# A change to a kernel

A Trainium2 kernel in raw Bass. Each change is traced through the code before it is run; then its result is given, and at the end why.

## The kernel

This version passes the check below. Parts that the changes do not touch are left out, as marked.

~~~python
from contextlib import ExitStack
import numpy as np
import concourse.bass as bass
from concourse import mybir
F32 = mybir.dt.float32
BF16 = mybir.dt.bfloat16
ALU = mybir.AluOpType
ACT = mybir.ActivationFunctionType
AX = mybir.AxisListType
P = 128
D = 128
S = 64
HEADS = 16
DH = 64
HD = 8
# ... lines 16 to 18 left out
FCH = [(0, 128), (128, 128), (256, 96)]
GROUP = 4
QMAX = 127.0
MAGIC = 12582912.0
# ... lines 23 to 26 left out
CONSTS = {}
def constants():
    cols, at = [], 0
# ... lines 30 to 57 left out
    return np.concatenate(cols, axis=1)
constants()
CW = sum(w for _, _, w in CONSTS.values())
def after(eng, sem, t, back=0, per=1):
    if isinstance(t, int) and t - back < 0:
        return
    eng.wait_ge(sem, (t - back + 1) * per)
def gate(k, eng):
    eng.sem_inc(k["gates"], 1)
# ... lines 67 to 70 left out
def skewed(eng, n, pieces, unroll=2):
    deepest = max(lag for lag, _ in pieces)
    start = min(-(-(deepest + 4) // unroll) * unroll, n)
    def step(u, parity):
        for lag, piece in pieces:
            t = u - lag
            if not isinstance(t, int) or 0 <= t < n:
                piece(t, (parity - lag) % unroll)
    for u in range(start):
        step(u, u % unroll)
    if start < n:
        with eng.Fori(start // unroll, n // unroll) as i:
            for m in range(unroll):
                step(i * unroll + m, m)
    for u in range(n, n + deepest):
        step(u, u % unroll)
def tile_of(tensor, t):
    return tensor[:, t * D:(t + 1) * D] if isinstance(t, int) else tensor[:, bass.ds(t * D, D)]
# ... lines 89 to 94 left out
    at, rows, width = CONSTS[name]
    return k["constant"][0:rows, at:at + width]
def allocator(nc, ctx, prefix):
    def sb(name, shape, dt=F32):
        return ctx.enter_context(nc.sbuf_tensor(f"{prefix}_{name}", shape, dt))
    def ps(name, dt=F32):
        return ctx.enter_context(nc.psum_tensor(f"{prefix}_{name}", [P, 2048 // (4 if dt == F32 else 2)], dt))
    def sem(name):
        handle = ctx.enter_context(nc.semaphore(f"{prefix}_{name}"))
        USED.add(handle.num)
        return handle
# ... lines 106 to 110 left out
        def _(pool):
            numbers = sorted(USED)
            first = 0
            for n in range(1, len(numbers) + 1):
                if n == len(numbers) or numbers[n] != numbers[n - 1] + 1:
                    pool.sem_clear(range(numbers[first], numbers[n - 1] + 1))
                    first = n
# ... lines 118 to 123 left out
    sb, _, _ = allocator(k["nc"], res, "late")
# ... lines 125 to 136 left out
    for to, frm in parts:
        sp.dma_start(to, frm, allow_slow_non_contiguous=True).then_inc(loaded, 16)
# ... lines 139 to 141 left out
    sb, _, _ = allocator(nc, res, "w")
    k["constant"] = sb("constant", [P, CW])
    k["X"] = sb("x", [P, k["NT"] * D])
    k["H"] = sb("h", [P, k["NT"] * D])
# ... lines 146 to 175 left out
        sb, ps, sem = allocator(nc, ctx, "prep")
# ... lines 177 to 197 left out
        loaded, cleared, tposed, tcopied = sem("loaded"), sem("cleared"), sem("transposed"), sem("transposes_copied")
# ... lines 199 to 252 left out
            def _(sp):
                sp.dma_start(*loads[0]).then_inc(first_loaded, 16)
                for to, frm in loads[2::2]:
                    sp.dma_start(to, frm, allow_slow_non_contiguous=True).then_inc(loaded, 16)
                for c0 in range(0, k["NT"], 8):
                    n = min(8, k["NT"] - c0)
                    sp.dma_start(k["X"][:, c0 * D:(c0 + n) * D].rearrange("p (t d) -> p t d", d=D),
                                 dr["x"].rearrange("(t p) d -> p t d", p=P)[:, c0:c0 + n, :]).then_inc(x_loaded, 16)
                sp.wait_ge(loaded, 16 * (len(loads) - 2))
                sp.wait_ge(x_loaded, 16 * -(-k["NT"] // 8))
            @block.scalar
            def _(act):
                act.dma_start(*loads[1]).then_inc(first_loaded, 16)
                for to, frm in loads[3::2]:
                    act.dma_start(to, frm, allow_slow_non_contiguous=True).then_inc(loaded, 16)
            @block.gpsimd
            def _(pool):
                pool.memset(k["ones"][:, :], 1.0).then_inc(cleared, 1)
                pool.memset(k["neg_half"][:, :], -0.5).then_inc(cleared, 1)
                pool.memset(k["eps_ln"][:, :], EPS_LN).then_inc(cleared, 1)
                pool.memset(k["eps_rms"][:, :], EPS_RMS).then_inc(cleared, 1)
                pool.memset(k["eps_qk"][:, :], HD * EPS_RMS).then_inc(cleared, 1)
                pool.memset(fmax[:, :], 1.0).then_inc(cleared, 1)
                pool.memset(k["f_sg"][:, :], 0.0).then_inc(cleared, 1)
                pool.memset(k["f_su"][:, :], 0.0).then_inc(cleared, 1)
# ... lines 278 to 379 left out
    sb, ps, sem = allocator(nc, ctx, prefix + "n")
# ... lines 381 to 395 left out
    pool.tensor_tensor(norm["rstd"][:, s:s + 1], norm["ve"][:, s:s + 1], k["neg_half"][:, 0:1], ALU.pow).then_inc(norm["rstd_done"], 1)
# ... lines 397 to 401 left out
def wide_attention(k, cross):
    nc, NT, X = k["nc"], k["NT"], k["X"]
# ... lines 404 to 407 left out
    scale = float(DH) ** -0.5
    with ExitStack() as ctx:
        sb, ps, sem = allocator(nc, ctx, name)
# ... lines 411 to 433 left out
        q_psum, q_done, k_done, v_psum, v_done = sem("q_psum"), sem("q"), sem("k"), sem("v_psum"), sem("v")
# ... lines 435 to 437 left out
        y_psum, xb_done, x_done = sem("y_psum"), sem("x_plus_bias"), sem("x")
        with nc.Block() as block:
            if cross:
                @block.sync
                def _(sp):
                    def load(t, s):
                        after(sp, cT_psum, t, 2)
                        src = k["dram"]["ctx_1024"]
                        src = src[t * P:(t + 1) * P, :] if isinstance(t, int) else src[bass.ds(t * P, P), :]
                        sp.dma_start(cx[:, s, :], src).then_inc(ctx_in[s], 16)
                    skewed(sp, NT, [(0, load)])
            @block.tensor
            def _(pe):
# ... lines 451 to 509 left out
                def attend(t, s):
# ... lines 511 to 514 left out
                    for b in range(2):
                        after(pe, o_done, t, 1, per=2)
                        pe.wait_ge(p_done, t * 2 + b + 1)
                        if cross:
                            for n in range(8):
                                for e in range(2):
                                    last = pe.matmul(oo[b][e * 64:e * 64 + 64, n * S:(n + 1) * S], vz[:, s, b, n, e, :],
                                                     pt[:, s, b, n * S:(n + 1) * S], start=True, stop=True)
                        else:
                            last = pe.matmul(oo[b][:, :], vz[:, s, b, 0, :, :].rearrange("p a b -> p (a b)"),
                                             pt[:, s, b, :], start=True, stop=True)
                        last.then_inc(o_psum, 1)
                def output(t, s):
                    after(pe, o_done, t, per=2)
                    after(pe, x_done, t, 1)
                    for n in range(8):
                        last = pe.matmul(yy[:, 0:D], oT[:, s, n, :, :].rearrange("p a b -> p (a b)"), wo[:, n, :],
# ... lines 532 to 541 left out
            def _(act):
# ... lines 543 to 554 left out
                def keys(t, s):
                    after(act, s_psum, t, 2, per=2)
                    for b in range(2):
                        act.wait_ge(k_psum, t * 2 + b + 1)
                        for c in range(4):
                            ch = 4 * b + c
                            act.activation(kT[:, s, ch, :], pp[b][:, c * P:(c + 1) * P], ACT.Identity,
                                           bias=k["x_bk"][:, ch:ch + 1]).then_inc(k_done, 1)
# ... lines 563 to 578 left out
                def turned(t, s):
# ... lines 580 to 586 left out
                def exponent(t, s):
                    after(act, shifted, t, per=2)
                    act.activation(sc[:, s, :, :, :], sc[:, s, :, :, :], ACT.Exp,
                                   scale=scale if cross else 1.0).then_inc(exp_done, 1)
# ... lines 591 to 604 left out
            def _(dve):
                def measure(t, s):
                    norm_measure(k, norm, dve, tile_of(X, t), t, s)
                def apply(t, s):
                    norm_apply(norm, dve, tile_of(X, t), t, s)
                def queries(t, s):
                    after(dve, s_psum, t, 2, per=2)
                    for b in range(2):
                        dve.wait_ge(q_psum, t * 2 + b + 1)
                        for half in range(2):
                            r = slice(half * 64, half * 64 + 64)
                            for seq in range(2):
                                last = dve.tensor_tensor(qz[r, s, 4 * b:4 * b + 4, seq, half * 64:half * 64 + 64],
# ... lines 618 to 658 left out
            def _(pool):
                def rsqrt(t, s):
                    norm_rsqrt(k, norm, pool, t, s)
                def normalise(t, s):
                    after(pool, inv_done, t)
                    v = sc[:, s, :, :, :].rearrange("p b c j -> p (b c) j")
                    pool.tensor_tensor(v, v, bcast(rs[:, s, :], 2, S), ALU.mult).then_inc(prob_done, 1)
                skewed(pool, NT, [(0, rsqrt), (3, normalise)])
def narrow_cross_attention(k):
    nc, NT, X = k["nc"], k["NT"], k["X"]
    ident = const(k, "ident")
    heads = const(k, "head_of_row")
    scale = float(HD) ** -0.5
    VW = HD + 1
    with ExitStack() as ctx:
        sb, ps, sem = allocator(nc, ctx, "ca")
# ... lines 675 to 695 left out
        zeroed, one = sem("zeroed"), sem("ones")
        cT_psum, cT_done, q_psum, q_done, k_done, kz_done = (sem("cT_psum"), sem("cT"), sem("qk_psum"), sem("q"),
# ... lines 698 to 702 left out
        oT_psum, oT_done, y_psum, xb_done, x_done = (sem("outT_psum"), sem("outT"), sem("y_psum"),
                                                     sem("x_plus_bias"), sem("x"))
        with nc.Block() as block:
            @block.sync
            def _(sp):
                def load(t, s):
                    at = slice(t * P, (t + 1) * P) if isinstance(t, int) else bass.ds(t * P, P)
                    after(sp, cT_psum, t, 2)
                    sp.dma_start(cx[:, s, :], k["dram"]["ctx_1024"][at, :]).then_inc(ctx_in[s], 16)
                    after(sp, biased, t, 2, per=2)
                    sp.dma_start(mask[:, s, :], k["dram"]["mask"][at, :]).then_inc(mask_in[s], 16)
                skewed(sp, NT, [(0, load)])
            @block.tensor
            def _(pe):
                def turn(t, s):
# ... lines 718 to 721 left out
                    pe.transpose(misc[:, 0:P], norm["xn"][:, s, :], ident).then_inc(norm["xT_psum"], 1)
                    pe.transpose(misc[:, P:2 * P], cx[:, s, :], ident).then_inc(cT_psum, 1)
                def project(t, s):
                    after(pe, norm["xT_done"], t)
                    after(pe, cT_done, t)
                    after(pe, q_done, t, 1, per=4)
                    after(pe, k_done, t, 1, per=4)
                    for g in range(2):
                        pe.matmul(misc2[:, g * P:(g + 1) * P], k["c_wq"][:, g, :, :].rearrange("p a b -> p (a b)"), norm["xT"][:, s, :],
                                  start=True, stop=True)
                    for g in range(2):
                        last = pe.matmul(misc2[:, (2 + g) * P:(3 + g) * P], k["c_wk"][:, g, :, :].rearrange("p a b -> p (a b)"),
                                         cT[:, s, :], start=True, stop=True)
                    last.then_inc(q_psum, 1)
                def project_values(t, s):
                    pe.wait_ge(cT_done, min(t + 2, NT) if isinstance(t, int) else t + 2)
                    after(pe, v_done, t, 1, per=4)
                    pe.matmul(misc[:, 2 * P:3 * P], cT[:, s, :], k["c_wv"][:, :], start=True, stop=True).then_inc(v_psum, 1)
                def scores(t, s):
                    after(pe, q_done, t, per=4)
# ... lines 742 to 746 left out
                def turn_probs(t, s):
                    after(pe, exp_done, t)
                    for b in range(2):
                        after(pe, p_done, t, 1, per=2)
                        for n in range(4):
                            h = 8 * b + 2 * n
                            last = pe.transpose(pp[b][:, n * P:(n + 1) * P],
                                                sc[:, s, h:h + 2, :].rearrange("p a b -> p (a b)"), ident)
                        last.then_inc(p_psum, 1)
                def attend(t, s):
# ... lines 757 to 759 left out
                    for n in range(8):
                        for b in range(2):
                            r = slice(b * 64, b * 64 + 64)
                            last = pe.matmul(av[r, n * 2 * VW:(n + 1) * 2 * VW], pt[:, s, n, r],
                                             vz[:, s, n, b, :, :].rearrange("p e d -> p (e d)"), start=True, stop=True)
                    last.then_inc(a_psum, 1)
                def turn_out(t, s):
                    after(pe, o_done, t)
                    after(pe, x_done, t, 1)
                    pe.transpose(yy[:, 0:P], o[:, s, :, :].rearrange("p h d -> p (h d)"), ident).then_inc(oT_psum, 1)
                def output(t, s):
                    after(pe, oT_done, t)
                    pe.matmul(yy[:, P:2 * P], oT[:, s, :], k["c_wo"][:, :], start=True, stop=True).then_inc(y_psum, 1)
                pe.wait_ge(zeroed, 3)
                pe.wait_ge(one, 2)
                skewed(pe, NT, [(6, turn_out), (5, turn_probs), (6, output), (2, project), (3, project_values), (5, attend),
                                (3, scores), (1, turn)])
            @block.scalar
            def _(act):
                def turned(t, s):
                    after(act, cT_psum, t)
                    after(act, v_psum, t, 2)
                    act.activation(norm["xT"][:, s, :], misc[:, 0:P], ACT.Copy).then_inc(norm["xT_done"], 1)
                    act.activation(cT[:, s, :], misc[:, P:2 * P], ACT.Copy).then_inc(cT_done, 1)
                def values(t, s):
                    after(act, v_psum, t)
                    after(act, a_psum, t, 2)
                    for b in range(2):
                        for e in range(2):
                            act.activation(vz[e * 64:e * 64 + 64, s, :, b, e, 0:HD],
                                           misc[b * 64:b * 64 + 64, 2 * P:3 * P].rearrange("p (n e d) -> p n e d", n=8, e=2)[:, :, e, :],
                                           ACT.Copy).then_inc(v_done, 1)
# ... lines 792 to 794 left out
                def probsT(t, s):
                    after(act, a_psum, t, 2)
                    for b in range(2):
                        act.wait_ge(p_psum, t * 2 + b + 1)
                        act.activation(pt[:, s, 4 * b:4 * b + 4, :].rearrange("p a b -> p (a b)"), pp[b][:, :], ACT.Copy).then_inc(p_done, 1)
                def outT(t, s):
                    after(act, oT_psum, t)
                    act.activation(oT[:, s, :], yy[:, 0:P], ACT.Copy).then_inc(oT_done, 1)
                def queries_keys(t, s):
# ... lines 804 to 807 left out
                    for b in range(2):
                        r = slice(b * 64, b * 64 + 64)
                        for g in range(2):
                            act.activation(kt[r, s, g, :], v[r, 1, g, b, :], ACT.Identity, bias=k["c_bk"][r, g:g + 1]).then_inc(k_done, 1)
                    for b in range(2):
                        r = slice(b * 64, b * 64 + 64)
                        for g in range(2):
                            act.activation(qz[r, s, g, b * S:b * S + S], v[r, 0, g, b, :], ACT.Identity, bias=k["c_bq"][r, g:g + 1]).then_inc(q_done, 1)
                act.wait_ge(zeroed, 3)
                act.wait_ge(one, 2)
                skewed(act, NT, [(6, outT), (5, probsT), (2, queries_keys), (3, values), (4, exponent), (1, turned)])
            @block.vector
            def _(dve):
                def measure(t, s):
                    norm_measure(k, norm, dve, tile_of(X, t), t, s)
                def apply(t, s):
                    norm_apply(norm, dve, tile_of(X, t), t, s)
                def softmax(t, s):
                    landed(dve, mask_in, t, s)
                    after(dve, p_psum, t, 2, per=2)
                    for g in range(2):
                        dve.wait_ge(s_psum, t * 2 + g + 1)
                        dve.scalar_tensor_tensor(out=sc[:, s, 8 * g:8 * g + 8, :], in0=ss[g][:, :].rearrange("p (h j) -> p h j", j=S),
                                                 scalar=scale, in1=bcast(mask[:, s, :], 1, 8),
                                                 op0=ALU.mult, op1=ALU.add).then_inc(biased, 1)
                    after(dve, biased, t, per=2)
                    dve.tensor_reduce(mx[:, s, :], sc[:, s, :, :], AX.X, ALU.max).then_inc(max_done, 1)
                    after(dve, max_done, t)
                    dve.tensor_tensor(sc[:, s, :, :], sc[:, s, :, :], bcast(mx[:, s, :], 2, S), ALU.subtract).then_inc(shifted, 1)
                def normalise(t, s):
# ... lines 838 to 842 left out
                    dve.tensor_tensor(o[:, s, :, :], v[:, :, 0:HD], bcast(rs[:, s, :], 2, HD), ALU.mult).then_inc(o_done, 1)
                def residual(t, s):
                    after(dve, y_psum, t)
                    after(dve, xb_done, t)
                    dve.tensor_tensor(tile_of(X, t), yy[:, P:2 * P], xb[:, s, :], ALU.add).then_inc(x_done, 1)
                def copy_x(t, s):
                    dve.tensor_tensor(xb[:, s, :], tile_of(X, t), k["c_row"][:, :], ALU.add).then_inc(xb_done, 1)
                dve.memset(qz[:, :, :, :], 0.0).then_inc(zeroed, 1)
                dve.memset(vz[:, :, :, :, :, :], 0.0).then_inc(zeroed, 1)
                dve.memset(kz[:, :, :, :, :], 0.0).then_inc(zeroed, 1)
                dve.wait_ge(zeroed, 3)
                for e in range(2):
                    v = vz[e * 64:e * 64 + 64, :, :, :, e, HD].rearrange("p s n b -> p (s n) b")
                    dve.memset(v, 1.0).then_inc(one, 1)
                skewed(dve, NT, [(4, softmax), (6, residual), (0, measure), (1, apply), (5, copy_x), (5, normalise)])
            @block.gpsimd
            def _(pool):
                def rsqrt(t, s):
                    norm_rsqrt(k, norm, pool, t, s)
                def blocks(t, s):
                    after(pool, k_done, t, per=4)
                    after(pool, s_psum, t, 2, per=2)
                    for g in range(2):
                        pool.tensor_tensor(kz[:, s, g, :, :], bcast(kt[:, s, g, :], 1, 8), bcast(heads, 2, S), ALU.mult).then_inc(kz_done, 1)
                pool.wait_ge(zeroed, 3)
                skewed(pool, NT, [(0, rsqrt), (2, blocks)])
def ffn(k):
    nc, NT, X, H = k["nc"], k["NT"], k["X"], k["H"]
    ident = const(k, "ident")
    NG = NT // GROUP
    GW = GROUP * P
    with ExitStack() as ctx:
# ... lines 875 to 881 stand in the diff
        sact = sb("sact", [P, 2])
        sinv = sb("sinv", [P, 2])
        sgate = sb("sgate", [P, 3])
        sup = sb("sup", [P, 3])
        sdown = sb("sdown", [P, D])
        scales = [sem(f"scales{n}") for n in range(2)]
        stats_done, mv_done, ve_done, rstd_done, normed = sem("stats"), sem("mean_var"), sem("var_eps"), sem("rstd"), sem("normed")
        stats, mv = sb("stats", [P, 2, GROUP, 6]), sb("mv", [P, 2, GROUP, 2])
        ve, rstd = sb("ve", [P, 2, GROUP]), sb("rstd", [P, 2, GROUP])
        def scale_steps(dve, n, top_ready):
            dve.wait_ge(top_ready, 1)
            dve.tensor_scalar(sig[:, n:n + 1], sig[:, n:n + 1], 1.0, None, ALU.add).then_inc(scales[n], 1)
            dve.wait_ge(scales[n], 1)
            dve.reciprocal(sig[:, n:n + 1], sig[:, n:n + 1]).then_inc(scales[n], 1)
            dve.wait_ge(scales[n], 2)
            dve.scalar_tensor_tensor(out=sact[:, n:n + 1], in0=sig[:, n:n + 1], scalar=1.0 / QMAX, in1=alltop[:, n:n + 1],
# ... lines 898 to 909 stand in the diff
                    for n in range(GROUP):
                        dve.bn_stats(stats[:, s, n, :], tile_of(X, g * GROUP + n)).then_inc(stats_done, 1)
                def mean_variance(g, s):
                    after(dve, stats_done, g, per=GROUP)
                    after(dve, normed, g, 2, per=GROUP)
# ... lines 915 to 930 stand in the diff
                dve.tensor_scalar(sgate[:, :], k["f_sg"][:, :], sact[:, 0:1], None, ALU.mult)
                dve.tensor_scalar(sup[:, :], k["f_su"][:, :], sact[:, 0:1], None, ALU.mult)
            @block.gpsimd
            def _(pool):
                def rsqrt(g, s):
                    after(pool, mv_done, g, per=GROUP)
                    pool.tensor_tensor(ve[:, s, :], mv[:, s, :, 1], bcast(k["eps_ln"][:, 0], 1, GROUP), ALU.add).then_inc(ve_done, 1)
# ... lines 938 to 945 stand in the diff
            xr = sb2("xr", [P, 2, GW])
            xq = sb2("xq", [P, 2, GW], BF16)
            xqT = sb2("xqT", [P, 2, GW], BF16)
            sil = sb2("sil", [P, 3, GW])
# ... lines 950 to 956 stand in the diff
                return tensor[:, g * GW:(g + 1) * GW] if isinstance(g, int) else tensor[:, bass.ds(g * GW, GW)]
# ... lines 958 to 968 stand in the diff
                        dve.tensor_scalar(xq[:, s, :], xr[:, s, :], MAGIC, None, ALU.subtract).then_inc(q_done, 1)
                    def hidden(c):
                        f0, fn = FCH[c]
                        def piece(g, s):
                            dve.wait_ge(u_psum, g * 3 + c + 1)
                            dve.wait_ge(s_done, g * 3 + c + 1)
                            cols = slice(g * GW, (g + 1) * GW) if isinstance(g, int) else bass.ds(g * GW, GW)
# ... lines 976 to 994 stand in the diff
                    def turn(g, s):
                        after(pe, q_done, g)
                        after(pe, t_done, g, 2)
                        for n in range(GROUP):
                            last = pe.transpose(tp[s][:, n * P:(n + 1) * P], xq[:, s, n * P:(n + 1) * P], identb[:, :])
                        last.then_inc(t_psum, 1)
                    def products(g, s):
                        after(pe, t_done, g)
                        for c, (f0, fn) in enumerate(FCH):
                            after(pe, s_done, g, 1, per=3)
# ... lines 1005 to 1013 stand in the diff
                        act.activation(xqT[:, s, :], tp[s][:, 0:GW], ACT.Copy).then_inc(t_done, 1)
                    def silu(g, s):
                        for c, (f0, fn) in enumerate(FCH):
# ... lines 1017 to 1042 stand in the diff
                                          yp[s][:, :].rearrange("p (n c) -> p n c", n=GROUP), bcast(sdown[:, :], 1, GROUP),
                                          ALU.mult).then_inc(scaled, 1)
# ... lines 1045 to 1070 stand in the diff
    groups = const(k, "group_of_row")
    mask = const(k, "mask_local" if local else "mask_global")
    rope = const(k, "rope_local" if local else "rope_global")
    w, wo = k["s_w"][local], k["s_wo"][local]
    VW = HD + 1
    NQK = HEADS + KVG
    with ExitStack() as ctx:
        sb, ps, sem = allocator(nc, ctx, "lo" if local else "gl")
        stats, mv = sb("stats", [P, 2, 6]), sb("mv", [P, 2, 2])
        ve, rstd = sb("ve", [P, 2]), sb("rstd", [P, 2])
        rstats, rmv = sb("rstats", [P, 2, 6]), sb("rmv", [P, 2, 2])
        ms, rms = sb("ms", [P, 2]), sb("rms", [P, 2])
        hn = sb("hn", [P, 2, D])
        hT = sb("hT", [P, 2, P])
        rc, rsn = sb("rc", [P, 2, NQK, HD]), sb("rsn", [P, 2, NQK, HD])
        rot, sq = sb("rot", [P, 2, NQK, HD]), sb("sq", [P, 2, NQK, HD])
        qk_ms, qk_r = sb("qk_ms", [P, 2, NQK]), sb("qk_r", [P, 2, NQK])
        qn = sb("qn", [P, 2, 4, 4, HD])
        kn = sb("kn", [P, 2, KVG, HD])
        qT = sb("qT", [P, 2, 2, 4, S])
        kz = sb("kz", [P, 2, 2, KVG, S])
        vz = sb("vz", [P, 4, 2, 2, 2, VW])
        pr = sb("pr", [P, 2, 8, 2, S])
        rs = sb("rs", [P, 2, HEADS])
        o = sb("o", [P, 2, HEADS, HD])
# ... lines 1096 to 1099 left out
        names = ("stats", "mean_var", "var_eps", "rstd", "hidden", "rms_stats", "rms_mean_var", "mean_square", "rms_ve",
                 "rms", "normed", "hT_psum", "hT", "qkv_psum", "cos", "sin", "rotated", "squared", "qk_ms", "qk_mse", "qk_r",
                 "qkn", "v", "qkT_psum", "qT", "k_blocks", "scores_psum", "exp", "av_psum", "inverse", "out",
                 "outT_psum", "outT", "y_psum", "hsum", "x", "zeroed", "masked", "ones")
        sg = {n: sem(n) for n in names}
        late_loaded = sem("late_weights")
        with nc.Block() as block:
            if not local:
                @block.sync
                def _(sp):
                    load_late_weights(k, sp, late_loaded)
            @block.tensor
            def _(pe):
                def turn(t, four):
                    s = four % 2
                    after(pe, sg["normed"], t)
# ... lines 1116 to 1132 left out
                def scores(t, four):
# ... lines 1134 to 1136 left out
                    for b in range(2):
                        after(pe, sg["exp"], t, 1, per=2)
                        for g in range(2):
                            last = pe.matmul(ss[b][:, g * 256:(g + 1) * 256],
                                             kz[:, s, b, 2 * g:2 * g + 2, :].rearrange("p g j -> p (g j)"),
                                             qT[:, s, b, :, :].rearrange("p r i -> p (r i)"), start=True, stop=True)
                        last.then_inc(sg["scores_psum"], 1)
                def attend(t, four):
# ... lines 1145 to 1148 left out
                    for n in range(8):
                        for b in range(2):
                            last = pe.matmul(av[b * 64:b * 64 + 64, n * 2 * VW:(n + 1) * 2 * VW], pr[:, s, n, b, :],
                                             vz[:, four, n // 4, b, :, :].rearrange("p e d -> p (e d)"), start=True, stop=True)
                    last.then_inc(sg["av_psum"], 1)
# ... lines 1154 to 1158 left out
                def output(t, four):
                    s = four % 2
                    after(pe, sg["outT"], t)
                    pe.matmul(yy[:, P:2 * P], oT[:, s, :], wo[:, :], start=True, stop=True).then_inc(sg["y_psum"], 1)
                pe.wait_ge(sg["masked"], 8)
                pe.wait_ge(sg["ones"], 2)
                skewed(pe, NT, [(4, turn_queries_keys), (6, turn_out), (2, project), (5, attend), (6, output), (1, turn), (4, scores)], 4)
            @block.scalar
            def _(act):
                def turned(t, four):
# ... lines 1169 to 1171 left out
                    act.activation(hT[:, s, :], misc[:, 0:P], ACT.Copy).then_inc(sg["hT"], 1)
                def values(t, four):
# ... lines 1174 to 1176 left out
                    for b in range(2):
                        for e in range(2):
                            act.activation(vz[e * 64:e * 64 + 64, four, :, b, e, 0:HD],
                                           qkv[b * 64:b * 64 + 64, D + 32:D + 64].rearrange("p (n e d) -> p n e d", n=2, e=2)[:, :, e, :],
                                           ACT.Copy).then_inc(sg["v"], 1)
                def queriesT(t, four):
# ... lines 1183 to 1185 left out
                    act.activation(qT[0:32, s, :, :, :].rearrange("p b r i -> p r b i"),
                                   tq[0:32, :].rearrange("p (r b i) -> p r b i", r=4, b=2), ACT.Copy).then_inc(sg["qT"], 1)
                def key_blocks(t, four):
# ... lines 1189 to 1191 left out
                    for g in range(KVG):
                        act.activation(kz[0:32, s, :, g, :], tk[0:32, 0:P].rearrange("p (b j) -> p b j", b=2), ACT.Copy,
                                       scale=groups[0:32, g:g + 1]).then_inc(sg["k_blocks"], 1)
                def exponent(t, four):
                    s = four % 2
                    after(act, sg["av_psum"], t, 2)
                    for b in range(2):
                        act.wait_ge(sg["scores_psum"], t * 2 + b + 1)
                        act.activation(pr[:, s, :, b, :], ss[b][:, :].rearrange("p (n i) -> p n i", i=S), ACT.Exp,
                                       scale=HD * float(HD) ** -0.5).then_inc(sg["exp"], 1)
                def outT(t, four):
                    s = four % 2
                    after(act, sg["outT_psum"], t)
                    act.activation(oT[:, s, :], yy[:, 0:P], ACT.Copy).then_inc(sg["outT"], 1)
                act.wait_ge(sg["ones"], 2)
                skewed(act, NT, [(4, queriesT), (6, outT), (4, key_blocks), (2, values), (1, turned), (4, exponent)], 4)
            @block.vector
            def _(dve):
                def hidden(t, four):
                    s = four % 2
                    dve.bn_stats(stats[:, s, :], tile_of(X, t)).then_inc(sg["stats"], 1)
                def hidden_mean(t, four):
                    s = four % 2
                    after(dve, sg["stats"], t)
                    after(dve, sg["rstd"], t, 2)
                    gate(k, dve)
                    dve.bn_aggr(mv[:, s, :], stats[:, s, :]).then_inc(sg["mean_var"], 1)
                def hidden_epsilon(t, four):
                    s = four % 2
                    after(dve, sg["mean_var"], t)
                    dve.tensor_scalar(ve[:, s:s + 1], mv[:, s, 1:2], EPS_LN, None, ALU.add).then_inc(sg["var_eps"], 1)
                def normed_hidden(t, four):
                    s = four % 2
                    after(dve, sg["rstd"], t)
                    dve.tensor_scalar(tile_of(H, t), tile_of(X, t), mv[:, s, 0:1], rstd[:, s:s + 1],
                                      ALU.subtract, ALU.mult).then_inc(sg["hidden"], 1)
                def rms_measure(t, four):
                    s = four % 2
                    if not local:
                        after(dve, sg["hidden"], t)
                        gate(k, dve)
                    dve.bn_stats(rstats[:, s, :], tile_of(H, t)).then_inc(sg["rms_stats"], 1)
                def rms_mean(t, four):
                    s = four % 2
                    after(dve, sg["rms_stats"], t)
                    gate(k, dve)
                    dve.bn_aggr(rmv[:, s, :], rstats[:, s, :]).then_inc(sg["rms_mean_var"], 1)
                def rms_square(t, four):
# ... lines 1240 to 1242 left out
                    dve.scalar_tensor_tensor(out=ms[:, s:s + 1], in0=rmv[:, s, 0:1], scalar=rmv[:, s, 0:1], in1=rmv[:, s, 1:2],
                                             op0=ALU.mult, op1=ALU.add).then_inc(sg["mean_square"], 1)
                def rms_epsilon(t, four):
                    s = four % 2
                    after(dve, sg["mean_square"], t)
                    dve.tensor_scalar(ms[:, s:s + 1], ms[:, s:s + 1], EPS_RMS, None, ALU.add).then_inc(sg["rms_ve"], 1)
                def rms_apply(t, four):
# ... lines 1250 to 1252 left out
                    dve.tensor_scalar(hn[:, s, :], tile_of(H, t), rms[:, s:s + 1], None, ALU.mult).then_inc(sg["normed"], 1)
                def rotate(t, four):
# ... lines 1255 to 1258 left out
                    dve.tensor_tensor(rc[:, s, :, :], qk, bcast(rope[:, 0:HD], 1, NQK), ALU.mult).then_inc(sg["cos"], 1)
                    sn = rsn[:, s, :, :].rearrange("p h (i two) -> p h i two", two=2)
                    sin = rope[:, HD:2 * HD].rearrange("p (i two) -> p i two", two=2)
                    for n in range(2):
                        dve.tensor_tensor(sn[:, :, :, n], pairs[:, :, :, 1 - n], bcast(sin[:, :, n], 1, NQK), ALU.mult).then_inc(sg["sin"], 1)
                def rotate_sum(t, four):
# ... lines 1265 to 1267 left out
                    dve.tensor_tensor(rot[:, s, :, :], rc[:, s, :, :], rsn[:, s, :, :], ALU.add).then_inc(sg["rotated"], 1)
                def qk_measure(t, four):
                    s = four % 2
                    after(dve, sg["rotated"], t)
                    dve.tensor_tensor(sq[:, s, :, :], rot[:, s, :, :], rot[:, s, :, :], ALU.mult).then_inc(sg["squared"], 1)
                def qk_sum(t, four):
# ... lines 1274 to 1276 left out
                    dve.tensor_reduce(qk_ms[:, s, :], sq[:, s, :, :], AX.X, ALU.add).then_inc(sg["qk_ms"], 1)
# ... lines 1278 to 1307 left out
                def residual_x(t, four):
# ... lines 1309 to 1332 left out
            def _(pool):
                def rsqrt(t, four):
                    s = four % 2
                    after(pool, sg["var_eps"], t)
                    after(pool, sg["hidden"], t, 2)
                    pool.tensor_tensor(rstd[:, s:s + 1], ve[:, s:s + 1], k["neg_half"][:, 0:1], ALU.pow).then_inc(sg["rstd"], 1)
                def rms_rsqrt(t, four):
                    s = four % 2
                    after(pool, sg["rms_ve"], t)
                    after(pool, sg["normed"], t, 2)
                    pool.tensor_tensor(rms[:, s:s + 1], ms[:, s:s + 1], k["neg_half"][:, 0:1], ALU.pow).then_inc(sg["rms"], 1)
                def qk_rsqrt(t, four):
                    s = four % 2
                    after(pool, sg["qk_mse"], t)
                    after(pool, sg["qkn"], t, 2, per=2)
                    pool.tensor_tensor(qk_r[:, s, :], qk_ms[:, s, :], k["neg_half"][:, 0:NQK], ALU.pow).then_inc(sg["qk_r"], 1)
                shift = 0 if local else 2
                front = [] if local else [(0, rsqrt)]
                skewed(pool, NT, front + [(shift, rms_rsqrt), (2 + shift, qk_rsqrt)], 4)
def last_layer(k):
    nc, NT, X = k["nc"], k["NT"], k["X"]
    NG, GW = NT // GROUP, GROUP * P
    ident = const(k, "ident")
    with ExitStack() as ctx:
        sb, ps, sem = allocator(nc, ctx, "la")
        stats, mv = sb("stats", [P, 2, GROUP, 6]), sb("mv", [P, 2, GROUP, 2])
        ve, rstd = sb("ve", [P, 2, GROUP]), sb("rstd", [P, 2, GROUP])
        xn = sb("xn", [P, 2, GROUP, D])
        xT = sb("xT", [P, 2, GW])
# ... lines 1362 to 1366 left out
        stats_done, mv_done, ve_done, rstd_done, normed = sem("stats"), sem("mean_var"), sem("var_eps"), sem("rstd"), sem("normed")
        xT_psum, xT_done, y_psum, tanh_done, back_psum = sem("xT_psum"), sem("xT"), sem("y_psum"), sem("tanh"), sem("back_psum")
        out_done, stored = sem("out"), [sem(f"stored{s}") for s in range(2)]
        with nc.Block() as block:
            @block.tensor
            def _(pe):
                def turn(g, s):
                    after(pe, normed, g, per=GROUP)
                    after(pe, xT_done, g, 2)
                    for n in range(GROUP):
                        last = pe.transpose(turned_ps[s][:, n * P:(n + 1) * P], xn[:, s, n, :], ident)
                    last.then_inc(xT_psum, 1)
                def product(g, s):
                    after(pe, xT_done, g)
                    after(pe, tanh_done, g, 2)
                    pe.matmul(product_ps[s][:, :], k["l_w"][:, :], xT[:, s, :], start=True, stop=True).then_inc(y_psum, 1)
                def turn_back(g, s):
                    after(pe, tanh_done, g)
                    after(pe, out_done, g, 2)
                    for n in range(GROUP):
                        last = pe.transpose(back_ps[s][:, n * P:(n + 1) * P], th[:, s, n * P:(n + 1) * P], ident)
                    last.then_inc(back_psum, 1)
                skewed(pe, NG, [(1, turn), (2, product), (3, turn_back)])
            @block.scalar
            def _(act):
                def turned(g, s):
                    after(act, xT_psum, g)
                    after(act, y_psum, g, 2)
                    act.activation(xT[:, s, :], turned_ps[s][:, :], ACT.Copy).then_inc(xT_done, 1)
                def tanh(g, s):
                    after(act, y_psum, g)
                    after(act, back_psum, g, 2)
                    act.activation(th[:, s, :], product_ps[s][:, :], ACT.Tanh, bias=k["l_bias"][:, 0:1]).then_inc(tanh_done, 1)
                skewed(act, NG, [(1, turned), (2, tanh)])
            @block.vector
            def _(dve):
                def statistics(g, s):
                    for n in range(GROUP):
                        dve.bn_stats(stats[:, s, n, :], tile_of(X, g * GROUP + n)).then_inc(stats_done, 1)
                def mean_variance(g, s):
# ... lines 1407 to 1411 left out
                def apply(g, s):
                    after(dve, rstd_done, g)
                    after(dve, xT_psum, g, 2)
                    for n in range(GROUP):
                        dve.tensor_scalar(xn[:, s, n, :], tile_of(X, g * GROUP + n), mv[:, s, n, 0:1], rstd[:, s, n:n + 1],
                                          ALU.subtract, ALU.mult).then_inc(normed, 1)
# ... lines 1418 to 1424 left out
            def _(pool):
                def rsqrt(g, s):
                    after(pool, mv_done, g, per=GROUP)
                    pool.tensor_tensor(ve[:, s, :], mv[:, s, :, 1], bcast(k["eps_ln"][:, 0], 1, GROUP), ALU.add).then_inc(ve_done, 1)
                    after(pool, ve_done, g)
                    after(pool, normed, g, 2, per=GROUP)
                    pool.tensor_tensor(rstd[:, s, :], ve[:, s, :], k["neg_half"][:, 0:GROUP], ALU.pow).then_inc(rstd_done, 1)
                skewed(pool, NG, [(0, rsqrt)])
            @block.sync
            def _(sp):
                def store(g, s):
                    after(sp, out_done, g)
                    at = slice(g * GW, (g + 1) * GW) if isinstance(g, int) else bass.ds(g * GW, GW)
                    sp.dma_start(k["dram"]["out"][at, :].rearrange("(n p) d -> p n d", p=P),
                                 out[:, s, :].rearrange("p (n d) -> p n d", n=GROUP)).then_inc(stored[s], 16)
                skewed(sp, NG, [(0, store)])
                for s in range(2):
                    sp.wait_ge(stored[s], 16 * len(range(s, NG, 2)))
# ... lines 1443 to 1473 left out
~~~

## The check

Each version is built for the chip and then run in the instruction-level simulator with its race detector on. The run must end, and the outputs must be finite and agree with the reference within bounds. A version can fail by a data race, a semaphore race, a deadlock, NaN or inf, wrong values, a read of memory that it has not written, or a refusal by the build. The simulator fills memory that was never written with NaN and refuses most reads of bytes that still belong to an earlier tile. The race detector takes semaphore waits and drains, with what follows from them, as order. Queue order serves between TensorE's matmuls and transposes, except in the row-tile case below; on another engine it does not order a compute instruction's write after an earlier compute instruction's read, whatever the distance. It also counts as data races, when nothing orders them, two engines on one PSUM bank and 32-partition quadrant, reads included; two matmuls from different row tiles of one tiling mode into one bank and quadrant; and two Pool instructions in which different Q7 cores both read or both write the same 16 partitions, the cores being counted from each operand's start partition. A wait on an engine's compute instruction covers its earlier compute instructions. Most reads of SBUF or PSUM bytes last written under another tensor's name are refused, padding included.

## Change 1, to the kernel above

~~~diff
--- before.py
+++ after.py
@@ -875,7 +875,9 @@
         sb, ps, sem = allocator(nc, ctx, "ff")
         HT = sb("hidden", [P, 3, NT * P])
         identb = sb("identb", [P, P], BF16)
-        amax = sb("amax", [P, 3])
+        amax = sb("amax", [P, NG, 3])
+        xmax = sb("xmax", [P, NG])
+        offset = sb("offset", [P, 2, GROUP])
         top = sb("top", [P, 2])
         alltop = sb("alltop", [P, 2])
         sig = sb("sig", [P, 2])
@@ -898,12 +900,18 @@
                                      op0=ALU.mult, op1=ALU.mult).then_inc(scales[n], 1)
             dve.wait_ge(scales[n], 3)
             dve.reciprocal(sinv[:, n:n + 1], sact[:, n:n + 1]).then_inc(scales[n], 1)
-        e_done, top_done, all_done, cleared = sem("exp_clip"), sem("top"), sem("all_top"), sem("cleared")
+        e_done, top_done, all_done, offset_done = sem("exp_clip"), sem("top"), sem("all_top"), sem("offset")
         with nc.Block() as block:
             @block.scalar
             def _(act):
                 act.activation(sig[:, :], k["f_clip"][:, :], ACT.Exp, scale=-1.0).then_inc(e_done, 1)
                 act.activation(identb[:, :], ident, ACT.Copy)
+                def apply(g, s):
+                    after(act, offset_done, g)
+                    for n in range(GROUP):
+                        act.activation(tile_of(H, g * GROUP + n), tile_of(X, g * GROUP + n), ACT.Identity,
+                                       bias=offset[:, s, n:n + 1], scale=rstd[:, s, n:n + 1]).then_inc(normed, 1)
+                skewed(act, NG, [(1, apply)])
             @block.vector
             def _(dve):
                 def statistics(g, s):
@@ -915,16 +923,19 @@
                     gate(k, dve)
                     for n in range(GROUP):
                         dve.bn_aggr(mv[:, s, n, :], stats[:, s, n, :]).then_inc(mv_done, 1)
-                def apply(g, s):
+                def offsets(g, s):
                     after(dve, rstd_done, g)
-                    for n in range(GROUP):
-                        t = g * GROUP + n
-                        dve.tensor_scalar(tile_of(H, t), tile_of(X, t), mv[:, s, n, 0:1], rstd[:, s, n:n + 1],
-                                          ALU.subtract, ALU.mult).then_inc(normed, 1)
-                dve.memset(amax[:, :], 0.0).then_inc(cleared, 1)
-                skewed(dve, NG, [(2, apply), (0, statistics), (0, mean_variance)])
-                dve.wait_ge(normed, NT)
-                dve.tensor_reduce(top[:, 0:1], H[:, :], AX.X, ALU.max, apply_absolute_value=True).then_inc(top_done, 1)
+                    after(dve, normed, g, 2, per=GROUP)
+                    dve.scalar_tensor_tensor(out=offset[:, s, :], in0=mv[:, s, :, 0], scalar=-1.0, in1=rstd[:, s, :],
+                                             op0=ALU.mult, op1=ALU.mult).then_inc(offset_done, 1)
+                def largest(g, s):
+                    after(dve, normed, g, per=GROUP)
+                    cols = slice(g * GW, (g + 1) * GW) if isinstance(g, int) else bass.ds(g * GW, GW)
+                    to = xmax[:, g:g + 1] if isinstance(g, int) else xmax[:, bass.ds(g, 1)]
+                    dve.tensor_reduce(to, H[:, cols], AX.X, ALU.max, apply_absolute_value=True).then_inc(top_done, 1)
+                skewed(dve, NG, [(1, offsets), (0, statistics), (3, largest), (0, mean_variance)])
+                dve.wait_ge(top_done, NG)
+                dve.tensor_reduce(top[:, 0:1], xmax[:, :], AX.X, ALU.max).then_inc(top_done, 1)
                 dve.wait_ge(e_done, 1)
                 scale_steps(dve, 0, all_done)
                 dve.wait_ge(scales[0], 4)
@@ -938,8 +949,9 @@
                     after(pool, ve_done, g)
                     after(pool, normed, g, 2, per=GROUP)
                     pool.tensor_tensor(rstd[:, s, :], ve[:, s, :], k["neg_half"][:, 0:GROUP], ALU.pow).then_inc(rstd_done, 1)
+                pool.memset(amax[:, :, :], 0.0)
                 skewed(pool, NG, [(0, rsqrt)])
-                pool.wait_ge(top_done, 1)
+                pool.wait_ge(top_done, NG + 1)
                 pool.partition_all_reduce(alltop[:, 0:1], top[:, 0:1], P, bass.bass_isa.ReduceOp.max).then_inc(all_done, 1)
         with ExitStack() as c2:
             sb2, ps2, sem2 = allocator(nc, c2, "up")
@@ -950,7 +962,7 @@
             tp = [ps2(f"tp{n}", BF16) for n in range(2)]
             gp = [ps2(f"g{n}") for n in range(3)]
             up = [ps2(f"u{n}") for n in range(3)]
-            r1, r2, q_done, t_psum, t_done = sem2("clip_high"), sem2("rounded"), sem2("quantised"), sem2("xT_psum"), sem2("xT")
+            r1, r2, q_done, t_psum, t_done = sem2("rounded"), sem2("clipped"), sem2("quantised"), sem2("xT_psum"), sem2("xT")
             g_psum, u_psum, s_done, h_done = sem2("gate_psum"), sem2("up_psum"), sem2("silu"), sem2("hidden")
             top2, all2 = sem2("top"), sem2("all_top")
             def group_of(tensor, g):
@@ -958,11 +970,6 @@
             with nc.Block() as block:
                 @block.vector
                 def _(dve):
-                    def clip_high(g, s):
-                        dve.tensor_scalar(xr[:, s, :], group_of(H, g), sinv[:, 0:1], QMAX, ALU.mult, ALU.min).then_inc(r1, 1)
-                    def clip_low(g, s):
-                        after(dve, r1, g)
-                        dve.tensor_scalar(xr[:, s, :], xr[:, s, :], -QMAX - 1.0, MAGIC, ALU.max, ALU.add).then_inc(r2, 1)
                     def integers(g, s):
                         after(dve, r2, g)
                         after(dve, t_psum, g, 2)
@@ -976,19 +983,26 @@
                             dve.scalar_tensor_tensor(out=HT[0:fn, c, cols], in0=up[c][0:fn, :], scalar=sup[0:fn, c:c + 1],
                                                      in1=sil[0:fn, c, :], op0=ALU.mult, op1=ALU.mult).then_inc(h_done, 1)
                         return piece
-                    skewed(dve, NG, [(3, hidden(0)), (0, clip_high), (3, hidden(1)), (0, clip_low), (3, hidden(2)), (0, integers)])
-                    dve.wait_ge(h_done, 3 * NG)
-                    for c, (f0, fn) in enumerate(FCH):
-                        last = dve.tensor_reduce(amax[0:fn, c:c + 1], HT[0:fn, c, :], AX.X, ALU.max, apply_absolute_value=True)
-                    last.then_inc(top2, 1)
-                    dve.wait_ge(top2, 1)
-                    dve.tensor_reduce(top[:, 1:2], amax[:, :], AX.X, ALU.max).then_inc(top2, 1)
+                    def largest(g, s):
+                        cols = slice(g * GW, (g + 1) * GW) if isinstance(g, int) else bass.ds(g * GW, GW)
+                        at = slice(g, g + 1) if isinstance(g, int) else bass.ds(g, 1)
+                        after(dve, h_done, g, per=3)
+                        dve.tensor_reduce(amax[:, at, 0:2].rearrange("p g c -> p (g c)"), HT[:, 0:2, cols], AX.X, ALU.max, apply_absolute_value=True)
+                        dve.tensor_reduce(amax[0:96, at, 2], HT[0:96, 2, cols], AX.X, ALU.max, apply_absolute_value=True).then_inc(top2, 1)
+                    skewed(dve, NG, [(4, hidden(0)), (1, integers), (4, hidden(1)), (4, hidden(2)), (5, largest)])
+                    dve.wait_ge(top2, NG)
+                    dve.tensor_reduce(top[:, 1:2], amax[:, :, :].rearrange("p g c -> p (g c)"), AX.X, ALU.max).then_inc(top2, 1)
                     scale_steps(dve, 1, all2)
                     dve.wait_ge(scales[1], 4)
                     dve.tensor_scalar(sdown[:, :], k["f_sd"][:, :], sact[:, 1:2], None, ALU.mult)
                 @block.gpsimd
                 def _(pool):
-                    pool.wait_ge(top2, 2)
+                    def clipped(g, s):
+                        after(pool, r1, g)
+                        gate(k, pool)
+                        pool.tensor_scalar(xr[:, s, :], xr[:, s, :], MAGIC + QMAX, MAGIC - QMAX - 1.0, ALU.min, ALU.max).then_inc(r2, 1)
+                    skewed(pool, NG, [(0, clipped)])
+                    pool.wait_ge(top2, NG + 1)
                     pool.partition_all_reduce(alltop[:, 1:2], top[:, 1:2], P, bass.bass_isa.ReduceOp.max).then_inc(all2, 1)
                 @block.tensor
                 def _(pe):
@@ -1005,9 +1019,12 @@
                             pe.matmul(gp[c][0:fn, :], k["f_wg"][:, f0:f0 + fn], xqT[:, s, :], start=True, stop=True).then_inc(g_psum, 1)
                             after(pe, h_done, g, 1, per=3)
                             pe.matmul(up[c][0:fn, :], k["f_wu"][:, f0:f0 + fn], xqT[:, s, :], start=True, stop=True).then_inc(u_psum, 1)
-                    skewed(pe, NG, [(1, turn), (2, products)])
+                    skewed(pe, NG, [(2, turn), (3, products)])
                 @block.scalar
                 def _(act):
+                    def scaled(g, s):
+                        after(act, q_done, g, 2)
+                        act.activation(xr[:, s, :], group_of(H, g), ACT.Copy, bias=MAGIC, scale=sinv[:, 0:1]).then_inc(r1, 1)
                     def turned(g, s):
                         after(act, t_psum, g)
                         after(act, u_psum, g, 2, per=3)
@@ -1017,26 +1034,22 @@
                             act.wait_ge(g_psum, g * 3 + c + 1)
                             after(act, h_done, g, 1, per=3)
                             act.activation(sil[0:fn, c, :], gp[c][0:fn, :], ACT.Silu, scale=sgate[0:fn, c:c + 1]).then_inc(s_done, 1)
-                    skewed(act, NG, [(1, turned), (2, silu)])
+                    skewed(act, NG, [(2, turned), (0, scaled), (3, silu)])
         with ExitStack() as c3:
             sb3, ps3, sem3 = allocator(nc, c3, "dn")
             hr = sb3("hr", [P, 2, 3, GW])
             hq = sb3("hq", [P, 2, 3, GW], BF16)
             yt = sb3("yt", [P, 2, GW])
             yp = [ps3(f"y{n}") for n in range(2)]
-            r1, r2, q_done, y_psum, scaled, x_done = sem3("clip_high"), sem3("rounded"), sem3("quantised"), sem3("y_psum"), sem3("scaled"), sem3("x")
+            r1, r2, q_done, y_psum, scaled, x_done = sem3("rounded"), sem3("clipped"), sem3("quantised"), sem3("y_psum"), sem3("scaled"), sem3("x")
             with nc.Block() as block:
                 @block.vector
                 def _(dve):
-                    def clip_high(g, s):
-                        cols = slice(g * GW, (g + 1) * GW) if isinstance(g, int) else bass.ds(g * GW, GW)
-                        after(dve, q_done, g, 2, per=3)
-                        for c, (f0, fn) in enumerate(FCH):
-                            dve.tensor_scalar(hr[0:fn, s, c, :], HT[0:fn, c, cols], sinv[0:fn, 1:2], QMAX, ALU.mult, ALU.min).then_inc(r1, 1)
-                    def clip_low(g, s):
-                        after(dve, r1, g, per=3)
-                        for c, (f0, fn) in enumerate(FCH):
-                            dve.tensor_scalar(hr[0:fn, s, c, :], hr[0:fn, s, c, :], -QMAX - 1.0, MAGIC, ALU.max, ALU.add).then_inc(r2, 1)
+                    def integers(g, s):
+                        after(dve, r2, g, per=2)
+                        after(dve, y_psum, g, 2)
+                        dve.tensor_scalar(hq[:, s, 0:2, :], hr[:, s, 0:2, :], MAGIC, None, ALU.subtract)
+                        dve.tensor_scalar(hq[0:96, s, 2, :], hr[0:96, s, 2, :], MAGIC, None, ALU.subtract).then_inc(q_done, 1)
                     def scale_down(g, s):
                         after(dve, y_psum, g)
                         dve.tensor_tensor(yt[:, s, :].rearrange("p (n c) -> p n c", n=GROUP),
@@ -1045,26 +1058,34 @@
                     def residual_x(g, s):
                         after(dve, scaled, g)
                         dve.tensor_tensor(group_of(X, g), group_of(X, g), yt[:, s, :], ALU.add).then_inc(x_done, 1)
-                    skewed(dve, NG, [(0, clip_high), (3, scale_down), (0, clip_low), (3, residual_x)])
+                    skewed(dve, NG, [(2, integers), (4, scale_down), (4, residual_x)])
                 @block.scalar
                 def _(act):
-                    def integers(g, s):
-                        after(act, r2, g, per=3)
-                        after(act, y_psum, g, 2)
-                        for c, (f0, fn) in enumerate(FCH):
-                            act.activation(hq[0:fn, s, c, :], hr[0:fn, s, c, :], ACT.Copy, bias=-MAGIC).then_inc(q_done, 1)
-                    skewed(act, NG, [(1, integers)])
+                    def scaled(g, s):
+                        cols = slice(g * GW, (g + 1) * GW) if isinstance(g, int) else bass.ds(g * GW, GW)
+                        after(act, q_done, g, 2)
+                        act.activation(hr[:, s, 0:2, :], HT[:, 0:2, cols], ACT.Copy, bias=MAGIC, scale=sinv[:, 1:2])
+                        act.activation(hr[0:96, s, 2, :], HT[0:96, 2, cols], ACT.Copy, bias=MAGIC, scale=sinv[0:96, 1:2]).then_inc(r1, 1)
+                    skewed(act, NG, [(0, scaled)])
+                @block.gpsimd
+                def _(pool):
+                    def clipped(g, s):
+                        after(pool, r1, g)
+                        gate(k, pool)
+                        for v in (hr[:, s, 0:2, :], hr[0:96, s, 2, :]):
+                            pool.tensor_scalar(v, v, MAGIC + QMAX, MAGIC - QMAX - 1.0, ALU.min, ALU.max).then_inc(r2, 1)
+                    skewed(pool, NG, [(1, clipped)])
                 @block.tensor
                 def _(pe):
                     def down(g, s):
-                        after(pe, q_done, g, per=3)
+                        after(pe, q_done, g)
                         after(pe, scaled, g, 2)
                         for n in range(GROUP):
                             for c, (f0, fn) in enumerate(FCH):
                                 last = pe.matmul(yp[s][:, n * P:(n + 1) * P], hq[0:fn, s, c, n * P:(n + 1) * P],
                                                  k["f_wd"][0:fn, c, :], start=(c == 0), stop=(c == 2))
                         last.then_inc(y_psum, 1)
-                    skewed(pe, NG, [(2, down)])
+                    skewed(pe, NG, [(3, down)])
 def narrow_self_attention(k, local):
     nc, NT, X, H = k["nc"], k["NT"], k["X"], k["H"]
     ident = const(k, "ident")
~~~

### Trace

1. The diff, hunk by hunk.
- Hunk 1: `amax` becomes [P, NG, 3]; new `xmax` [P, NG] and `offset` [P, 2, GROUP].
- Hunk 2: semaphore `cleared` is replaced by `offset_done`; ScalarE gets `apply` (lag 1), writing H from X with pointer bias and scale, incrementing `normed`.
- Hunk 3: VectorE `apply` becomes `offsets` (lag 1) and `largest` (lag 3); its memset goes; `top_done` counts to NG + 1.
- Hunk 4: Pool memsets `amax` with no increment, and waits for `top_done` NG + 1.
- Hunk 5: semaphore names only.
- Hunk 6: `clip_high` and `clip_low` leave VectorE in block "up".
- Hunk 7: per-group `largest` into `amax`; new lags; Pool `clipped` in place on `xr`; TensorE lags 2, 3.
- Hunk 8: ScalarE `scaled` writes `xr` with ACT.Copy, `bias=MAGIC`, `scale=sinv[:, 0:1]`.
- Hunk 9: block "dn": ScalarE lags of "up"; `integers` moves to VectorE; names.
- Hunk 10: ScalarE `scaled(g, s)` writes `hr`; Pool `clipped`; `down` waits `q_done` per 1, lag 3.

2. First block, `offset` and `rstd`. `offsets(g)` waits `rstd_done >= g+1` and `normed >= 4(g-1)`, so `apply(g-2)` has finished reading slot s. `apply(g)` waits `offset_done >= g+1`, which follows `rstd_done`, so `rstd` is visible to ScalarE. Pool overwrites `rstd[:, s]` for g+2 after `normed >= 4(g+1)`: `apply(g)` is done, and it followed `offsets(g)`. Both readers are covered.

3. `mv` and `stats`. `mean_variance(g+2)` waits `normed >= 4(g+1)`, which implies `offsets(g)` and `rsqrt(g)` completed. `statistics(g+2)` overwrites `stats[:, s]` read by `bn_aggr(g)`; at step g+1, `offsets(g)` waited `rstd_done >= g+1`, which follows `mv_done` of g. That wait lies earlier in the queue than `statistics(g+2)`, so the write is ordered.

4. Deadlock in the first block? VectorE step u: offsets(u-1), statistics(u), largest(u-3), mean_variance(u). At u=1 offsets(0) needs rsqrt(0), which needs mean_variance(0) from step 0. At u=2 mean_variance(2) needs `normed >= 4`, apply(0), which needs offsets(0), already issued. At u=3 largest(0) needs `normed >= 4`. The last step NG+2 runs largest(NG-1), needing `normed >= 4·NG`. Every wait points to earlier work. `top_done` reaches NG, the final reduce makes NG + 1, and Pool waits for that.

5. `amax` memset on Pool has no increment. Its first other access is in the next `nc.Block()`. The ordering is the block boundary, which `identb`, `sgate` and `sinv` also cross without a semaphore; the boundary's code is not printed. Rows 96 to 127 of column 2 keep 0.0 and the final reduce reads all [P, NG·3]: columns 0:2 written on 128 rows, column 2 on 96 rows plus the memset. No unwritten byte. The next Pool instructions touch `mv`, `ve`, `eps_ln`, all from partition 0, so each core stays on its own 16 partitions.

6. Block "up", `xr`. `scaled(g)` waits `q_done >= g-1`: integers(g-2) has read `xr[:, s]`, and it followed clipped(g-2). `clipped(g)` waits `r1 >= g+1`; `integers(g)` waits `r2 >= g+1` and `t_psum >= g-1`. All three semaphores count one per group. Ordered.

7. Deadlock in "up"? ScalarE step u: turned(u-2), scaled(u), silu(u-3). TensorE: turn(u-2), products(u-3). VectorE: hidden0(u-4), integers(u-1), hidden1, hidden2(u-4), largest(u-5). For g=0: scaled(0), clipped(0), integers(0), turn(0), turned(0) at ScalarE step 2, products(0) at TensorE step 3, silu(0) at ScalarE step 3. silu(1) at step 4 needs `h_done >= 3`: VectorE step 4 runs hidden0(0), then integers(3), which needs scaled(3) (ScalarE step 3, needing integers(1)) and turn(1) (TensorE step 3, before products(0)). products(1) at TensorE step 4 follows turn(2), needing integers(2) from VectorE step 3, then `h_done >= 3` from VectorE step 4. turned(3) at step 5 needs turn(3), after products(1). No cycle, and the middle and last trips repeat this pattern.

8. `largest` in "up" waits `h_done >= 3(g+1)` before reading HT, a same-engine read after write closed by a semaphore. Shapes: output [128, 2] against input [128, 2, 512]; output `amax[0:96, at, 2]` [96, 1] against [96, 512]. Only the second reduce increments `top2`; the wait on it covers the first. `top2` reaches NG, then NG + 1.

9. Arithmetic. ScalarE computes h·sinv + MAGIC with one rounding, per the Trainium skill, "ScalarE: Activation LUTs". Clipping to [MAGIC−128, MAGIC+127] after rounding equals rounding after clipping, since the bounds are integers. The unchanged `key_blocks` line shows Copy with a pointer scale, and the removed `integers` shows Copy with a float bias; both operands are FP32 SBUF. x·rstd − mean·rstd differs from (x − mean)·rstd by rounding only. Pool operands `xr`, `hr` are SBUF.

10. Block "dn", counts. `r1` one per group, `r2` two, waited `per=2`; `q_done` one, waited per 1 by `down` and by ScalarE. The two Pool instructions write disjoint columns from partition 0. `hq[:, s]` is overwritten after `y_psum >= g-1`. `yt[:, s]`: scale_down(g+2) overwrites what residual_x(g) read; `after(dve, scaled, g+1)` in between waits on scale_down(g+1), a later VectorE instruction, which covers residual_x(g).

11. The name `scaled` in "dn". `scaled` is bound to a semaphore at `r1, r2, q_done, y_psum, scaled, x_done = sem3(...)` in the scope of `ffn`. The new `def scaled(g, s)` is nested inside `def _(act)`, so it is a local of that function and does not rebind the outer name. That function uses `scaled` only in `skewed(act, NG, [(0, scaled)])`. `after(pe, scaled, g, 2)`, `after(dve, scaled, g)` and `.then_inc(scaled, 1)` sit in other functions and see the semaphore. The same holds in "up".

12. Deadlock in "dn"? VectorE step u: integers(u-2), scale_down(u-4), residual_x(u-4). integers(2) at step 4 needs down(0), which needs only `q_done >= 1`. down(2) needs `scaled >= 1`, scale_down(0), in step 4 after integers(2). integers(3) needs down(1), needing integers(1). integers(4) needs down(2), satisfied by step 4. ScalarE scaled(4) needs integers(2). No cycle. `yp[s]` is read by VectorE after `y_psum >= g+1` and rewritten after `scaled >= g+1`; yp[0] and yp[1] are separate banks.

13. Loop offsets. Inside `Fori`, `start >= deepest + 4`, so `t - back` stays non-negative for every lag. Register-indexed `xmax[:, bass.ds(g, 1)]` and `amax[:, at, 0:2].rearrange(...)` arise only when NG exceeds `start` (8 and 10); NT is not printed, and the Trainium skill does not say how the builder treats such a rearrange. ScalarE also gains dynamic slices through `tile_of` and `group_of`.

14. Weighing. No race, miscount or cycle follows from the printed lines. The riskiest new access is ScalarE overwriting `xr[:, s]` and `hr[:, s]` that Pool and VectorE used two groups earlier, closed by `after(act, q_done, g, 2)`. Remaining exposure is a build refusal of Copy with float bias plus pointer scale, of the dynamic slices or of Pool's min/max, and the unsignalled Pool memset at the block boundary. The forecast is a pass.

Verdict before the run: it passes the check (chance of passing: 66 in 100).

### Result

The version passed the check. It also gave the right result on a Trainium2 chip.

## Why change 1 passed

A near version failed with a data race:

~~~text
RaceCondition: Serialization hazard (Pool instruction with Q7 core 0 writing SBUF partitions 96-111 then Pool instruction with Q7 core 6 writing SBUF partitions 96-111): the earlier instruction is Pool instruction #462 and engine Pool is only synchronized with Pool instructions through #461 when the current instruction issues; two Q7 cores both reading, or both writing, the same 16 SBUF partitions at the same time can corrupt data and hang the Pool engine (seen on trn2 hardware). Make the Pool engine wait for the earlier instruction's completion before it issues the current one.
Earlier instruction:
[cut]
~~~

From that version to this one (the hunks that bear on the fault; 3 others are left out):

~~~diff
--- before.py
+++ after.py
@@ -950,5 +950,5 @@
                     after(pool, normed, g, 2, per=GROUP)
                     pool.tensor_tensor(rstd[:, s, :], ve[:, s, :], k["neg_half"][:, 0:GROUP], ALU.pow).then_inc(rstd_done, 1)
-                pool.memset(HT[96:P, 2, :], 0.0)
+                pool.memset(amax[:, :, :], 0.0)
                 skewed(pool, NG, [(0, rsqrt)])
                 pool.wait_ge(top_done, NG + 1)
@@ -986,7 +986,8 @@
                     def largest(g, s):
                         cols = slice(g * GW, (g + 1) * GW) if isinstance(g, int) else bass.ds(g * GW, GW)
-                        to = amax[:, g, :] if isinstance(g, int) else amax[:, bass.ds(g, 1), :].rearrange("p g c -> p (g c)")
+                        at = slice(g, g + 1) if isinstance(g, int) else bass.ds(g, 1)
                         after(dve, h_done, g, per=3)
-                        dve.tensor_reduce(to, HT[:, :, cols], AX.X, ALU.max, apply_absolute_value=True).then_inc(top2, 1)
+                        dve.tensor_reduce(amax[:, at, 0:2].rearrange("p g c -> p (g c)"), HT[:, 0:2, cols], AX.X, ALU.max, apply_absolute_value=True)
+                        dve.tensor_reduce(amax[0:96, at, 2], HT[0:96, 2, cols], AX.X, ALU.max, apply_absolute_value=True).then_inc(top2, 1)
                     skewed(dve, NG, [(4, hidden(0)), (1, integers), (4, hidden(1)), (4, hidden(2)), (5, largest)])
                     dve.wait_ge(top2, NG)
~~~

The fragile place is Pool's new memset, whose completion Pool does not wait for before the first `rsqrt` instruction. The deciding rule stands in the check and the message: two unordered Pool instructions race when different Q7 cores write the same 16 partitions, with cores counted from each operand's start partition.

The near version had `pool.memset(HT[96:P, 2, :], 0.0)`. It starts at partition 96, so core 0 writes 96-111; this is likely #462. The later instruction is likely `pool.tensor_tensor(ve[:, s, :], ...)`, which starts at 0, so core 6 writes 96-111. Its only wait, `mv_done`, counts VectorE work, which fits Pool being synchronized only through #461.

This version has `pool.memset(amax[:, :, :], 0.0)`, starting at partition 0, so each core keeps its partitions in both instructions. The zeros are needed because `amax[0:96, at, 2]` leaves rows 96 to 127 of column 2 unwritten, and the final reduce reads all 128. `largest`, and `scaled` in block "dn", read chunk 2 only as `HT[0:96, 2, cols]`, so `HT` needs no padding.

The near version on a chip: not run.

The trace in hindsight. Step 5 decided it: the memset and its Pool neighbours start at partition 0, and column 2's last 32 rows hold zeros. Step 14 ranked the `xr` and `hr` overwrite as riskier.

Step 1 is false in "Hunk 7: ... TensorE lags 2, 3"; that line stands in hunk 8.

Step 5 rested the memset's order on the unprinted block boundary. A printed line already closes it under the check's rule: `after(dve, rstd_done, g)` waits on a later Pool instruction, which covers the memset. Step 13 rested on the unprinted NT.

The result settles Copy with float bias plus pointer scale and Pool's min/max: both built and ran right on the chip. Whether the register-indexed slices were reached stays open.

To carry over. When a change adds a Pool instruction and nothing makes the next Pool instruction wait for it, compare the start partitions of their operands: a start at 96 beside an operand of 128 partitions that starts at 0 puts two Q7 cores on the same 16 partitions, even across different tensors, and that is a race when both read or both write them.
